# A change to a kernel

A Trainium2 kernel in raw Bass. Each change is traced through the code before it is run; then its result is given, and at the end why.

## The inputs

From the reference program:

~~~python
kernel_name = 'mk_sandwich_d1_jaxref_r8_8b7ca4'
~~~

The reference program's inputs, by name, type and shape:

~~~text
L0_attn_x: float32 [8, 512, 128]
L0_attn_w_qkv: float32 [192, 128]
L0_attn_w_proj: float32 [128, 128]
L0_attn_q_gain: float32 [16]
L0_ffn_centroids: float32 [8, 128]
L0_ffn_ln_g: float32 [8, 128]
L0_ffn_ln_b: float32 [8, 128]
L0_ffn_W1: float32 [8, 128, 512]
L0_ffn_b1: float32 [8, 512]
L0_ffn_W2: float32 [8, 512, 128]
L0_ffn_b2: float32 [8, 128]
~~~

## The kernel

This version passes the check below. Parts that the changes do not touch are left out, as marked.

~~~python
import concourse.bass as bass
from concourse import mybir
from contextlib import ExitStack
F32 = mybir.dt.float32
BF16 = mybir.dt.bfloat16
I32 = mybir.dt.int32
U32 = mybir.dt.uint32
ALU = mybir.AluOpType
ACT = mybir.ActivationFunctionType
AX = mybir.AxisListType
P = 128
BATCHES, SEQ, DIM = 8, 512, 128
HEADS, KV, HD = 16, 4, 8
REP = HEADS // KV
TB = SEQ // P
TILES = BATCHES * TB
QK = (HEADS + KV) * HD
QKV = QK + KV * HD
GROUP = 64
EXPERTS, FF = 8, 512
# ... lines 21 to 25 left out
PARTS = 3
Q_PART = [0, 1, 2, 0, 1, 0]
K_PART = [0, 0, 0, 1, 1, 2]
SHIFT_ROW = HD * len(Q_PART)
# ... lines 30 to 34 left out
ROW_X, ROW_U, ROW_R, ROW_ID, ROW = 0, DIM, 2 * DIM, 2 * DIM + 1, 2 * DIM + 2
TOKENS = BATCHES * SEQ
CAP = TOKENS + P
# ... lines 38 to 41 left out
T_ID, T_TRI, T_COS, T_SIN = 0, 128, 256, 256 + TB * QK
T_PREF = T_SIN + TB * QK
# ... lines 44 to 46 left out
DRAINED_BY = {"Y2": "dve", "P0": "act", "P1": "dve", "P2": "dve", "Y3": "dve", "O0": "act", "O1": "dve",
              "Y0": "dve", "P3": "dve", "P4": "dve", "O2": "act", "Y1": "dve", "O3": "dve", "O4": "dve"}
FULL = ["P0", "Y2", "P1", "P2", "Y3", "O0", "O1", "Y0", "P3", "P4", "O2", "Y1", "O3", "O4"]
PRO, FIRST, LOOP, LAST, END = range(5)
ORDER = {PRO: [s for s in FULL if s[0] == "P"],
         FIRST: [s for s in FULL if s[0] == "P" or s in ("Y0", "Y1")],
         LOOP: FULL,
         LAST: [s for s in FULL if s[0] != "P"],
         END: [s for s in FULL if s[0] == "O" or s in ("Y2", "Y3")]}
LOOPS = BATCHES - 2
MIXED = {PRO: 1, FIRST: 1, LOOP: LOOPS, LAST: 1, END: 1}
def base(per_phase, phase, i):
    done = sum(per_phase[p] * MIXED[p] for p in range(phase))
    return done + per_phase[phase] * (i - 1) if phase == LOOP else done
def counts(of):
    return {p: sum(1 for s in ORDER[p] if of(s)) for p in ORDER}
MISC = counts(lambda s: True)
BY = {e: counts(lambda s, e=e: DRAINED_BY[s] == e) for e in ("dve", "act")}
HEADS_IN = {PRO: 0, FIRST: HEADS, LOOP: HEADS, LAST: HEADS, END: 0}
PV_IN = {PRO: 0, FIRST: KV - 1, LOOP: KV, LAST: KV, END: 1}
YT_IN = {PRO: 0, FIRST: 2, LOOP: 4, LAST: 4, END: 2}
POST_IN = {PRO: 0, FIRST: 0, LOOP: 1, LAST: 1, END: 1}
PREP_IN = {PRO: 1, FIRST: 1, LOOP: 1, LAST: 0, END: 0}
def times(per_phase, n):
    return {p: per_phase[p] * n for p in per_phase}
def misc_value(phase, i, step):
    return base(MISC, phase, i) + ORDER[phase].index(step) + 1
def drained_value(phase, i, k):
    if k == 0:
        return "dve", base(BY["dve"], phase, i)
# ... lines 77 to 79 left out
    return e, base(BY[e], phase, i) + n
def sandwich(nc, x, w_qkv, w_proj, q_gain, centroids, ln_g, ln_b, W1, b1, W2, b2, tables, out):
# ... lines 82 to 84 left out
    with ctx:
        def sb(name, shape, dt=F32):
            return ctx.enter_context(nc.sbuf_tensor(name, shape, dt))
        def sem(name):
            return ctx.enter_context(nc.semaphore(name))
        table = sb("table", [P, T_ALL])
        ident = table[:, T_ID:T_ID + P]
        cos = table[:, T_COS:T_COS + TB * QK]
        sin = table[:, T_SIN:T_SIN + TB * QK]
# ... lines 94 to 100 stand in the diff
        w2 = sb("w2", [P, EXPERTS * FB * DIM])
        b2_all = sb("b2_all", [P, EXPERTS * DIM])
        b1_t = sb("b1_t", [P, EXPERTS * FB])
        g_t = sb("g_t", [P, EXPERTS])
        bb_t = sb("bb_t", [P, EXPERTS])
# ... lines 106 to 108 left out
        wt_qkv = sb("wt_qkv", [P, QKV])
        wt_proj = sb("wt_proj", [P, DIM])
        minus_half = sb("minus_half", [P, TILES])
        q_all = sb("q_all", [P, 2, HEADS, SEQ], BF16)
        q_op = q_all[0:KROWS]
        k_op = sb("k_op", [KROWS, 2, KV, SEQ], BF16)
# ... lines 115 to 125 stand in the diff
        rs = sb("rs", [P, TB, HEADS + KV])
        rs_t = sb("rs_t", [P, TB, HEADS + KV])
        big_f = sb("big_f", [1, 2])
        big_i = sb("big_i", [1, 1], I32)
        g_max = sb("g_max", [P, TB, HEADS])
        g_parts = sb("g_parts", [P, TB, PARTS, HEADS], BF16)
        g_turned = sb("g_turned", [PARTS * HEADS, SEQ], BF16)
        parts = sb("parts", [P, PARTS, TB, QK], BF16)
        k_parts = sb("k_parts", [P, TB, PARTS, KV * HD], BF16)
# ... lines 135 to 137 left out
        ya = sb("ya", [P, TB, HEADS, HD + 1])
        y_rl = sb("y_rl", [P, TB, HEADS])
        yn = sb("yn", [P, TB, HEADS, HD])
        ysq = sb("ysq", [P, TB, DIM])
        y_ms = sb("y_ms", [P, TB])
        ynt = sb("ynt", [P, SEQ])
        z = sb("z", [P, TB, DIM])
# ... lines 145 to 177 left out
        free = [x_all[:].rearrange("p a b -> p (a b)"),
# ... lines 179 to 205 left out
        ps = ctx.enter_context(nc.psum_tensor("ps", [P, 4096], F32))
        BANK = 512
        y_ps = ps[:, 6 * BANK:7 * BANK]
        misc_ps = ps[:, 7 * BANK:8 * BANK]
        passed = sem("passed")
        loaded_w = sem("loaded_w")
        loaded_x = sem("loaded_x")
        loaded_moe = sem("loaded_moe")
# ... lines 214 to 225 left out
        pv_done = sem("pv_done")
        yt_copied = sem("yt_copied")
        misc_ready = sem("misc_ready")
# ... lines 229 to 231 left out
        x_rstd_ready = sem("x_rstd_ready")
        qk_copied = sem("qk_copied")
        qk_sq = sem("qk_sq")
# ... lines 235 to 293 left out
        class Turn:
            def __init__(self, n, half, uses=None):
                self.n, self.half, self.at = n, half, half * STEP
                self.uses = n // 2 + 1 if uses is None else uses
            def later(self, by):
                return Turn(self.n + by, (self.half + by) % 2, self.uses + (self.half + by) // 2)
# ... lines 300 to 314 left out
        def sorted_loads(sp):
            def load(s):
                for t in range(STEP):
                    start = sp.value_load(starts_i[0:1, bass.ds(s.n * STEP + t, 1)], min_val=0,
                                          max_val=EXPERTS * CAP - P)
                    if not s.starts(2):
                        sp.wait_ge(srt_loaded[s.at + t], 16 * (s.uses - 1))
                    sp.dma_start(srt[:, bass.ds(s.n * STEP + t, 1), :].rearrange("p a c -> p (a c)"),
                                 rows[bass.ds(start, P), :]).then_inc(srt_loaded[s.at + t], 16)
            def body(s):
                if not is_last(s):
                    load(s.later(1))
                ex = experts_of(sp, s)
                for t in range(STEP):
                    if not s.starts(2):
                        sp.wait_ge(h_ps_ready, (s.n - 2) * STEP + t + 1)
                    sp.dma_start(w1_tile[:, s.at + t, :], w1[:, bass.ds(ex[t] * FF, FF)]
                                 ).then_inc(w1_moved[s.at + t], 16)
            load(Turn(0, 0))
            each_step(sp, body, ahead=1)
            for h in range(2):
                sp.wait_ge(stored[h], 16 * STEP * ((STEPS + 1 - h) // 2))
        YT_ORDER = {PRO: [], FIRST: [0, 1], LOOP: [2, 3, 0, 1], LAST: [2, 3, 0, 1], END: [2, 3]}
        def prev_y(phase, i, g):
            k = YT_ORDER[phase].index(g)
            if k:
                return misc_value(phase, i, f"Y{YT_ORDER[phase][k - 1]}")
            return base(MISC, phase, i)
        @block.sync
        def _(sp):
            x_v = x.rearrange("b (t p) d -> p (b t) d", p=P)
# ... lines 346 to 348 left out
            sp.dma_start(w_raw3[:, 0:3, :], wq_v).then_inc(loaded_w, 16)
            sp.dma_start(w_raw3[:, 3:5, :], wp_v).then_inc(loaded_w, 16)
            sp.dma_start(x_all[:, 0:TB, :], x_v[:, 0:TB, :]).then_inc(loaded_x, 16)
            sp.dma_start(table[:], tables).then_inc(loaded_t, 16)
            sp.dma_start(x_all[:, TB:2 * TB, :], x_v[:, TB:2 * TB, :]).then_inc(loaded_t, 16)
            sp.dma_start(gain[:], q_gain.unsqueeze(0).to_broadcast([P, HEADS])).then_inc(loaded_t, 16)
            sp.dma_start(rows8[0:EXPERTS, 0, :], centroids).then_inc(loaded_t, 16)
# ... lines 356 to 362 stand in the diff
                         W2.rearrange("e (c p) d -> p e c d", p=P)).then_inc(loaded_moe, 16)
            sp.dma_start(b2_all[:], b2.rearrange("e d -> (e d)").unsqueeze(0).to_broadcast([P, EXPERTS * DIM])
                         ).then_inc(loaded_moe, 16)
            big = gain_is_big(sp)
            def move(phase, i, half):
                if HEADS_IN[phase]:
                    with sp.If(big == 1):
                        hold(sp, guard_copied, i + 1)
                        sp.dma_start(q_op[SHIFT_ROW:SHIFT_ROW + PARTS, half, :, :], g_turned[:]
                                     ).then_inc(guard_loaded, 16)
                if not PREP_IN[phase]:
                    return
                sp.wait_ge(drained["dve"], base(BY["dve"], phase, i)
                           + sum(DRAINED_BY[s] == "dve" for s in ORDER[phase][:ORDER[phase].index("P4") + 1]))
                if phase == LOOP:
                    sp.wait_ge(scores_ready, base(HEADS_IN, phase, i))
                for n in range(len(Q_PART)):
                    sp.dma_start(q_op[HD * n:HD * n + HD, 1 - half, :, :], qt[:, Q_PART[n], :]
                                 ).then_inc(ops_loaded, 16)
                    sp.dma_start(k_op[HD * n:HD * n + HD, 1 - half, :, :],
                                 kt[32 * K_PART[n]:32 * K_PART[n] + 32, :]).then_inc(ops_loaded, 16)
            iterations(sp, move)
            sp.wait_ge(plan_ready, 1)
            for e in range(EXPERTS):
                first = sp.value_load(fill_i[0:1, e:e + 1], min_val=0, max_val=EXPERTS * CAP - P)
                sp.dma_start(rows[bass.ds(first, P), :], fill[:]).then_inc(filled, 16)
            sp.wait_ge(filled, 16 * EXPERTS)
            sp.wait_ge(scattered, 16 * TILES)
            sorted_loads(sp)
        def sorted_pool(pool):
            def add_bias(s):
                ex = experts_of(pool, s)
                for t in range(STEP):
# ... lines 396 to 398 left out
                    nc.gpsimd.tensor_tensor(ub[:, s.at + t, :].unsqueeze(1),
                                            srt[:, bass.ds(s.n * STEP + t, 1), ROW_U:ROW_U + DIM],
                                            b2_all[:, bass.ds(ex[t] * DIM, DIM)].unsqueeze(1), ALU.add
                                            ).then_inc(ub_ready, 1)
            def rstd(s):
                mine = y_rstd[:, s.at:s.at + STEP]
                hold(pool, y_var, s.n + 1)
                nc.gpsimd.tensor_scalar(mine, y_mv[:, s.at:s.at + STEP, 1], 1.0, LN_EPS, ALU.mult, ALU.add
# ... lines 407 to 409 left out
            def store(s):
                if not s.starts(2):
                    hold(pool, stored[s.half], 16 * STEP * (s.uses - 1))
# ... lines 413 to 416 left out
                for t in range(STEP):
                    hold(pool, res_ready, s.n * STEP + t + 1)
                    nc.gpsimd.indirect_dma_start(
                        out=out_rows, out_offset=bass.IndirectOffsetOnAxis(ap=ids[:, s.at + t:s.at + t + 1], axis=0),
                        in_=res[:, s.at + t, :], in_offset=None,
                        bounds_check=TOKENS - 1, oob_is_err=False).then_inc(stored[s.half], 16)
# ... lines 423 to 433 left out
        def _(pool):
            done = [0]
            def link(ins):
                done[0] += 1
                ins.then_inc(step_pool, 1)
            def settle():
                pool.wait_ge(step_pool, done[0])
            nc.gpsimd.memset(minus_half[:], -0.5).then_inc(pool_set, 1)
            nc.gpsimd.memset(k_op[:].rearrange("p a g s -> p (a g s)"), 1.0).then_inc(pool_set, 1)
            nc.gpsimd.memset(v_op[:], 0.0).then_inc(pool_set, 1)
            nc.gpsimd.memset(q_op.rearrange("p a g s -> p (a g s)").bitcast(U32), 0).then_inc(pool_set, 1)
            pool.wait_ge(pool_set, 4)
            nc.gpsimd.memset(v_op[:, :, :, :, HD:HD + 1], 1.0).then_inc(pool_set, 1)
            nc.gpsimd.iota(tok_all[:], pattern=[[P, TILES]], base=0,
# ... lines 448 to 450 left out
            def rsqrt(out_ap, in_ap, scale, eps, n, signal):
                link(nc.gpsimd.tensor_scalar(out_ap, in_ap, scale, eps, ALU.mult, ALU.add))
# ... lines 453 to 457 left out
            def body(phase, i, half):
                if phase == LOOP:
                    pool.sem_clear(step_pool)
                    done[0] = 0
                prep, post = PREP_IN[phase], POST_IN[phase]
                p_now = base(PREP_IN, phase, i) + 1
                o_now = base(POST_IN, phase, i) + 1
                def x_stats(n, lo, hi):
                    hold(pool, x_var, n)
                    rsqrt(x_rstd[:, lo:hi], x_mv[:, lo:hi, 1], 1.0, LN_EPS, hi - lo, x_rstd_ready)
                def mask(h):
                    n = base(HEADS_IN, phase, i) + h + 1
                    hold(pool, exp_done, n)
                    for first, step, blocks in DIAG:
                        a = probs[:, h % (2 * REP), first:first + P]
                        v = bass.AP(a.tensor, a.offset, [a.ap[0], [step, blocks], [1, P]])
                        nc.gpsimd.affine_select(out=v, in_=v, compare_op=ALU.is_ge, fill=0.0, base=0,
                                                pattern=[[0, blocks], [1, P]], channel_multiplier=-1
# ... lines 476 to 482 stand in the diff
                    nc.gpsimd.tensor_tensor(ysq[:], yv, yv, ALU.mult).then_inc(ysq_ready, 1)
                def rms_y():
                    hold(pool, y_ms_ready, o_now)
                    rsqrt(y_ms[:], y_ms[:], 1.0 / DIM, RMS_EPS, TB, y_rms)
                def rstd_z():
                    hold(pool, z_var, o_now)
                    rsqrt(z_rstd[:], z_mv[:, :, 1], 1.0, LN_EPS, TB, z_rstd_ready)
                def rstd_x2():
# ... lines 491 to 493 left out
                    link(nc.gpsimd.tensor_tensor(u_var[:], x2_rstd[:], x2_rstd[:], ALU.mult))
                    settle()
                    link(nc.gpsimd.tensor_tensor(u_var[:], u_var[:], x2_mv[:, :, 1], ALU.mult))
                    settle()
                    rsqrt(u_var[:], u_var[:], 1.0, LN_EPS, TB, u_rstd_ready)
                def scatter():
                    hold(pool, slot_ready, o_now)
                    for t in range(TB):
                        nc.gpsimd.indirect_dma_start(
                            out=rows, out_offset=bass.IndirectOffsetOnAxis(ap=slot[:, t:t + 1], axis=0),
                            in_=row_out[:, t, :], in_offset=None).then_inc(scattered, 16)
                if phase == PRO:
# ... lines 506 to 512 stand in the diff
                    if h in heads:
                        mask(h)
                    for f in side.get(h, []):
                        f()
            iterations(pool, body)
# ... lines 518 to 532 left out
        def _(act):
            def body(phase, i, half):
                def copy_y(g):
                    n = base(YT_IN, phase, i) + YT_ORDER[phase].index(g) + 1
                    act.wait_ge(pv_done, n)
                    if not (isinstance(n, int) and n == 1):
                        act.wait_ge(misc_ready, prev_y(phase, i, g))
                    nc.scalar.copy(yt[:], y_ps).then_inc(yt_copied, 1)
                def exp(h):
                    n = base(HEADS_IN, phase, i) + h
                    act.wait_ge(scores_ready, n + 1)
                    if h % REP == 0 and not (phase == FIRST and h < 2 * REP):
                        act.wait_ge(pv_done, (i * KV + h // REP) - 1)
# ... lines 546 to 548 left out
                def drain(step, dst):
                    act.wait_ge(misc_ready, misc_value(phase, i, step))
                    nc.scalar.copy(dst, misc_ps).then_inc(drained["act"], 1)
                for h in range(HEADS):
                    if h % REP == 0:
                        g = (h // REP - 2) % KV
                        if g in YT_ORDER[phase]:
# ... lines 556 to 562 stand in the diff
                    if h == 12 and POST_IN[phase]:
                        drain("O2", xnt[:])
            iterations(act, body)
            sorted_act(act)
        def sorted_pe(pe):
            pe.wait_ge(plan_ready, 1)
            def turn(s):
                if not s.starts(2):
                    pe.wait_ge(sxt_ready, (s.n - 1) * STEP)
                for t in range(STEP):
                    pe.wait_ge(sxn_ready, s.n * STEP + t + 1)
                    o = s.half * BANK + t * P
                    nc.tensor.transpose(ps[:, o:o + P], sxn[:, s.at + t, :], ident).then_inc(sxt_ps_ready, 1)
            def body(s):
# ... lines 577 to 589 left out
                for t in range(STEP):
# ... lines 591 to 593 left out
                    o = (5 + s.half) * BANK + t * P
                    for f in range(FB):
                        last = nc.tensor.matmul(ps[:, o:o + P], hid[:, s.at + t, f * P:(f + 1) * P],
                                                w2[:, bass.ds((ex[t] * FB + f) * DIM, DIM)],
# ... lines 598 to 602 left out
        def _(pe):
# ... lines 604 to 613 left out
            def guard(phase, i, half):
                hold(pe, ops_loaded, (i + 1) * 16 * 2 * len(Q_PART))
                if phase != FIRST:
                    hold(pe, exp_done, base(HEADS_IN, phase, i))
                with pe.Fori(0, KV) as g:
                    for r in range(REP):
                        for t in range(TB):
                            hold(pe, guard_read, (i * KV + g) * BLOCKS + r * TB + t + 1)
                            q_block = q_op[0:SHIFT_ROW, half, bass.ds(g * REP + r, 1), t * P:(t + 1) * P]
                            keys = k_op[0:SHIFT_ROW, half, bass.ds(g, 1), 0:P * (t + 1)]
# ... lines 624 to 633 left out
            def body(phase, i, half):
                def open_bank(step):
                    k = ORDER[phase].index(step)
                    if phase == PRO and k == 0:
# ... lines 638 to 653 left out
                def values(g, j):
# ... lines 655 to 669 left out
                    if j == TB - 1:
                        last.then_inc(pv_done, 1)
                def y_turn(g):
                    step = f"Y{g}"
                    open_bank(step)
                    pe.wait_ge(yt_copied, base(YT_IN, phase, i) + YT_ORDER[phase].index(g) + 1)
                    m = misc_ps
                    for t in range(TB):
                        last = nc.tensor.transpose(m[:, t * P:(t + 1) * P], yt[:, t * P:(t + 1) * P], ident)
                    last.then_inc(misc_ready, 1)
                def p_step(k):
                    step = f"P{k}"
                    open_bank(step)
                    m = misc_ps
                    n = base(PREP_IN, phase, i) + 1
# ... lines 685 to 688 left out
                    elif k in (1, 2):
                        if k == 1:
                            e = base(BY["act"], phase, i) + 1
                            pe.wait_ge(drained["act"], e)
                            if phase == PRO:
                                pe.wait_ge(wt_copied, 1)
                        for t in range(2):
                            tt = 2 * (k - 1) + t
                            last = nc.tensor.matmul(m[:, t * QKV:(t + 1) * QKV], xnt[:, tt * P:(tt + 1) * P],
                                                    wt_qkv[:], start=True, stop=True)
                    else:
# ... lines 700 to 702 left out
                        for c in range(2 if k == 3 else 1):
                            for t in range(TB):
                                o = (c * TB + t) * P
                                last = nc.tensor.transpose(mb[:, o:o + P], parts[:, c if k == 3 else 2, t, 0:P],
# ... lines 707 to 712 left out
                    last.then_inc(misc_ready, 1)
                def o_step(k):
                    step = f"O{k}"
                    open_bank(step)
                    m = misc_ps
                    n = base(POST_IN, phase, i) + 1
                    acts = base(BY["act"], phase, i) + PREP_IN[phase]
# ... lines 720 to 729 left out
                    elif k == 2:
                        pe.wait_ge(u_ready, n)
                        for t in range(TB):
                            last = nc.tensor.transpose(m[:, t * P:(t + 1) * P],
                                                       row_out[:, t, ROW_U:ROW_U + DIM], ident)
# ... lines 735 to 739 left out
                    else:
                        pe.wait_ge(onehot_ready, n)
                        for t in range(TB + 1):
                            o = m[:, t * EXPERTS:(t + 1) * EXPERTS]
                            for b in range(t):
                                last = nc.tensor.matmul(o, ones_b[:], onehot[:, b, :], start=(b == 0),
                                                        stop=(b == TB - 1))
# ... lines 747 to 755 stand in the diff
                    with pe.If(big == 1):
                        guard(phase, i, half)
                for h in range(HEADS):
                    if HEADS_IN[phase]:
                        scores(h)
                    g = h // REP - 1
                    if (phase in (LOOP, LAST)) or (phase == FIRST and g >= 0) or (phase == END and g < 0):
                        for j in segs.get(h % REP, []):
                            values(g, j)
                    for f, a in at_head.get(h, []):
                        name = {y_turn: "Y", p_step: "P", o_step: "O"}[f] + str(a)
# ... lines 767 to 770 left out
        def make_plan(dve, link, settle):
# ... lines 772 to 774 left out
            link(V.tensor_tensor(n_tok[0:1, :], region[0:1, :], bases, ALU.subtract))
            link(V.tensor_copy(fill_i[:], region[0:1, :]))
            settle()
            link(V.tensor_scalar(n_tiles[:], n_tok[0:1, :], float(P - 1), None, ALU.add))
# ... lines 779 to 787 left out
            link(V.tensor_tensor_scan(end_t[:], plan_ones, n_tiles[:], 0.0, ALU.mult, ALU.add))
            settle()
            start_t = plan_start
            link(V.tensor_tensor(start_t, end_t[:], n_tiles[:], ALU.subtract))
# ... lines 792 to 800 left out
            link(V.tensor_reduce(number, past[:, :, 1:EXPERTS], AX.X, ALU.add))
            local = plan_local
            full = [1, SORTED, EXPERTS]
            link(V.tensor_tensor(local, tiles.to_broadcast(full), start_t.unsqueeze(1).to_broadcast(full),
                                 ALU.subtract))
            settle()
            link(V.tensor_copy(experts_i[:].unsqueeze(2), number))
            link(V.tensor_scalar(local, local, float(P), None, ALU.mult))
# ... lines 809 to 811 left out
            link(V.tensor_tensor(local, local, bases.unsqueeze(1).to_broadcast(full), ALU.add))
            mine = plan_mine
            link(V.tensor_tensor(mine, past[:, :, 0:EXPERTS], past[:, :, 1:EXPERTS + 1], ALU.subtract))
            settle()
            link(V.tensor_tensor(local, local, mine, ALU.mult))
            settle()
            first = plan_first
            link(V.tensor_reduce(first, local, AX.X, ALU.add))
            settle()
            V.tensor_copy(starts_i[:].unsqueeze(2), first).then_inc(plan_ready, 1)
        def sorted_dve(dve):
            V = nc.vector
            dve.wait_ge(plan_ready, 1)
            def normed(s):
                for t in range(STEP):
# ... lines 827 to 830 left out
                    V.tensor_scalar(sxn[:, s.at + t, :].unsqueeze(1), srt[:, tile, ROW_U:ROW_U + DIM],
                                    srt[:, tile, ROW_R], None, ALU.mult).then_inc(sxn_ready, 1)
            def affine(s):
                ex = experts_of(dve, s)
                dve.wait_ge(sxt_ps_ready, (s.n + 1) * STEP)
                for t in range(STEP):
# ... lines 837 to 839 left out
                    V.tensor_scalar(sxt[:, s.at + t, :], ps[:, o:o + P], g_t[:, bass.ds(ex[t], 1)],
                                    bb_t[:, bass.ds(ex[t], 1)], ALU.mult, ALU.add).then_inc(sxt_ready, 1)
# ... lines 842 to 859 left out
            def results(s):
                dve.wait_ge(y_rstd_ready, s.n + 1)
                for t in range(STEP):
                    V.tensor_scalar(y_s[:, s.at + t, :], y_s[:, s.at + t, :], y_mv[:, s.at + t, 0:1],
                                    y_rstd[:, s.at + t:s.at + t + 1], ALU.subtract, ALU.mult).then_inc(y_normed, 1)
                for t in range(STEP):
                    dve.wait_ge(y_normed, s.n * STEP + t + 1)
                    if not s.starts(2):
                        dve.wait_ge(stored[s.half], 16 * STEP * (s.uses - 1))
                    V.tensor_tensor(res[:, s.at + t, :].unsqueeze(1), y_s[:, s.at + t, :].unsqueeze(1),
                                    srt[:, bass.ds(s.n * STEP + t, 1), 0:DIM], ALU.add).then_inc(res_ready, 1)
# ... lines 871 to 885 left out
        def _(dve):
            V = nc.vector
            done = [0]
            def link(ins):
                done[0] += 1
                ins.then_inc(step_dve, 1)
            def settle():
                dve.wait_ge(step_dve, done[0])
# ... lines 894 to 898 left out
            link(V.tensor_scalar(w_lo, w_f, -1.0, None, ALU.mult))
# ... lines 900 to 902 left out
            link(V.tensor_reduce(w_sc[:], w_q.rearrange("p (g c) -> p g c", c=GROUP), AX.X, ALU.add))
            settle()
            link(V.tensor_scalar(w_scb[:], w_sc[:], 1.0 / GROUP, None, ALU.mult))
# ... lines 906 to 908 left out
            link(V.tensor_scalar(w_th[:], w_sc[:], 257.0 / 512.0, None, ALU.mult))
# ... lines 910 to 918 left out
            link(V.tensor_tensor(w_q, w_q, w_lo, ALU.subtract))
            settle()
            link(V.tensor_tensor(wq3, wq3, sc3, ALU.mult))
            settle()
            link(V.tensor_tensor(w_t1[:], w_q, w_f, ALU.subtract))
            settle()
            link(V.tensor_tensor(w_bf[:], w_f, w_t1[:], ALU.add))
            settle()
            V.tensor_copy(w_f, w_bf[:]).then_inc(w_ready, 1)
            dve.wait_ge(loaded_t, 16 * 7)
# ... lines 929 to 934 stand in the diff
            settle()
            link(V.tensor_reduce(big_f[:, 0:1], rs_t[0:1, 0, 0:HEADS], AX.X, ALU.max))
            settle()
            link(V.tensor_scalar(big_f[:, 1:2], big_f[:, 0:1], GAIN_BOUND, None, ALU.is_gt))
            settle()
            V.tensor_copy(big_i[:], big_f[:, 1:2]).then_inc(gain_checked, 1)
            dve.sem_inc(guard_read, TB)
            link(V.tensor_scalar(gain[:], gain[:], float(HD) ** -0.5, None, ALU.mult))
# ... lines 943 to 946 left out
            link(V.tensor_copy(wt_qkv[:, P:QK].rearrange("p (d g) -> p g d", g=KV),
                               ps[:, P:QK].rearrange("p (g d) -> p g d", g=KV)))
            link(V.tensor_copy(wt_qkv[:, QK:QKV], ps[:, QK:QKV]))
            link(V.tensor_copy(wt_proj[:], ps[:, QKV:QKV + P]))
# ... lines 951 to 959 left out
            def guard(phase, i, half):
# ... lines 961 to 965 left out
                with dve.Fori(0, KV) as g:
                    dve.sem_clear(guard_step)
                    steps[0] = 0
                    for r in range(REP):
                        for t in range(TB):
                            hold(dve, guard_scores, (i * KV + g) * REP * TB + r * TB + t + 1)
                            diagonal = ps[:, t * BANK + t * P:t * BANK + t * P + P]
                            then(V.scalar_tensor_tensor(diagonal, table[:, T_TRI:T_TRI + P], -3.0e38, diagonal,
                                                        ALU.mult, ALU.add))
# ... lines 975 to 980 left out
                then(V.tensor_scalar(g_max[:], g_max[:], -1.0, None, ALU.mult))
                then(V.tensor_copy(g_parts[:, :, 0, :], g_max[:]))
                then(V.tensor_tensor(g_max[:], g_max[:], g_parts[:, :, 0, :], ALU.subtract))
                then(V.tensor_copy(g_parts[:, :, 1, :], g_max[:]))
                V.tensor_tensor(g_parts[:, :, 2, :], g_max[:], g_parts[:, :, 1, :], ALU.subtract
                                ).then_inc(guard_parts, 1)
                hold(dve, guard_turned, i + 1)
                if phase != FIRST:
# ... lines 989 to 991 left out
            def body(phase, i, half):
                if phase == LOOP:
                    dve.sem_clear(step_dve)
                    done[0] = 0
                prep, post = PREP_IN[phase], POST_IN[phase]
                p_now = base(PREP_IN, phase, i) + 1
                o_now = base(POST_IN, phase, i) + 1
                def ready(step):
                    dve.wait_ge(misc_ready, misc_value(phase, i, step))
                def x_stats(lo, hi):
                    for t in range(lo, hi):
                        link(V.bn_stats(stats[:, t, :], x_all[:, t, :]))
                    settle()
                    for t in range(lo, hi):
# ... lines 1006 to 1022 stand in the diff
                        if t < TB - 1:
                            link(ins)
                    ins.then_inc(xn_ready, 1)
                def drain_y(g):
                    ready(f"Y{g}")
                    src = misc_ps.rearrange("p (t h c) -> p t h c", t=TB, h=REP)[:, :, :, 0:HD + 1]
                    V.tensor_copy(ya[:, :, g * REP:(g + 1) * REP, :], src).then_inc(drained["dve"], 1)
# ... lines 1030 to 1041 stand in the diff
                        DRAINED_BY[s] == "dve" for s in ORDER[phase][:ORDER[phase].index("P2") + 1]))
                    V.memset(zstat[:, 0, 0:1], 0.0).then_inc(qk_copied, 1)
                    H = HEADS * HD // 2
                    K = KV * HD // 2
                    sin3 = sin.rearrange("p (t c) -> p t c", t=TB)
                    for a, b, n in ((0, H, H), (H, 0, H), (P, P + K, K), (P + K, P, K)):
                        link(V.tensor_tensor(swp[:, :, a:a + n], qk[:, :, b:b + n], sin3[:, :, a:a + n], ALU.mult))
                def sum_squares():
                    dve.wait_ge(qk_sq, p_now)
                    link(V.tensor_reduce(ss[:, :, 0:HEADS], sq[:, :, 0:P].rearrange("p t (d h) -> p t h d", h=HEADS),
                                         AX.X, ALU.add))
# ... lines 1053 to 1062 stand in the diff
                                         ALU.logical_shift_right))
                    settle()
                    link(V.tensor_scalar(rs[:].bitcast(I32), rs[:].bitcast(I32), -1, RSQRT_MAGIC,
                                         ALU.mult, ALU.add))
                def newton(n):
                    for _ in range(n):
                        settle()
                        link(V.scalar_tensor_tensor(rs_t[:], rs[:], -0.5, ss[:], ALU.mult, ALU.mult))
                        settle()
                        link(V.tensor_tensor(rs_t[:], rs_t[:], rs[:], ALU.mult))
                        settle()
                        link(V.scalar_tensor_tensor(rs[:], rs_t[:], 1.5, rs[:], ALU.add, ALU.mult))
                def scale_qk():
                    settle()
                    link(V.tensor_tensor(rs[:, :, 0:HEADS], rs[:, :, 0:HEADS],
                                         gain[:].unsqueeze(1).to_broadcast([P, TB, HEADS]), ALU.mult))
                    settle()
                    for t in range(TB):
                        link(V.tensor_tensor(qk[:, t, 0:P].rearrange("p (d h) -> p d h", h=HEADS),
                                             qk[:, t, 0:P].rearrange("p (d h) -> p d h", h=HEADS),
                                             rs[:, t, 0:HEADS].unsqueeze(1).to_broadcast([P, HD, HEADS]), ALU.mult))
                        link(V.tensor_tensor(qk[:, t, P:QK].rearrange("p (d g) -> p d g", g=KV),
                                             qk[:, t, P:QK].rearrange("p (d g) -> p d g", g=KV),
                                             rs[:, t, HEADS:].unsqueeze(1).to_broadcast([P, HD, KV]), ALU.mult))
                def split_parts():
# ... lines 1088 to 1101 stand in the diff
                def drain_parts(k):
                    step = f"P{k}"
                    ready(step)
                    if phase != PRO and k == 3:
                        dve.wait_ge(ops_loaded, (i + 1) * 16 * 2 * len(Q_PART))
                    src = misc_ps.bitcast(BF16)
                    if k == 3:
                        V.tensor_copy(qt[:, 0:2, :], src.rearrange("p (c s) -> p c s", c=2)
                                      ).then_inc(drained["dve"], 1)
                    else:
                        link(V.tensor_copy(qt[:, 2, :], src[:, 0:SEQ]))
                        V.tensor_copy(kt[:], src[0:KROWS, SEQ:2 * SEQ]).then_inc(drained["dve"], 1)
                def norm_y():
                    dve.wait_ge(drained["dve"], base(BY["dve"], phase, i) + sum(
                        DRAINED_BY[s] == "dve" for s in ORDER[phase][:ORDER[phase].index("Y3") + 1]))
                    link(V.reciprocal(y_rl[:], ya[:, :, :, HD]))
                    settle()
                    V.tensor_tensor(yn[:].rearrange("p t h d -> p (t h) d"),
                                    ya[:, :, :, 0:HD].rearrange("p t h d -> p (t h) d"),
                                    y_rl[:].rearrange("p t h -> p (t h)").unsqueeze(2)
                                    .to_broadcast([P, TB * HEADS, HD]), ALU.mult).then_inc(yn_ready, 1)
                def mean_y():
                    dve.wait_ge(ysq_ready, o_now)
                    V.tensor_reduce(y_ms[:], ysq[:], AX.X, ALU.add).then_inc(y_ms_ready, 1)
                def ln_stats(src, mv, signal):
                    for t in range(TB):
                        link(V.bn_stats(zstat[:, t, :], src(t)))
# ... lines 1129 to 1137 left out
                def drain_proj():
                    ready("O1")
                    dve.wait_ge(y_rms, o_now)
                    V.tensor_tensor(z[:], misc_ps.rearrange("p (t c) -> p t c", t=TB),
                                    y_ms[:].unsqueeze(2).to_broadcast([P, TB, DIM]), ALU.mult
                                    ).then_inc(drained["dve"], 1)
                    dve.wait_ge(drained["dve"], base(BY["dve"], phase, i) + sum(
                        DRAINED_BY[s] == "dve" for s in ORDER[phase][:ORDER[phase].index("O1") + 1]))
                    ln_stats(lambda t: z[:, t, :], z_mv, z_var)
                def residual():
                    dve.wait_ge(z_rstd_ready, o_now)
                    for t in range(TB):
                        link(V.tensor_scalar(z[:, t, :], z[:, t, :], z_mv[:, t, 0:1], z_rstd[:, t:t + 1],
                                             ALU.subtract, ALU.mult))
# ... lines 1152 to 1154 left out
                    link(V.tensor_tensor(row_out[:, :, 0:DIM], x_all[:, bass.ds((i - 1) * TB, TB), :], z[:],
                                         ALU.add))
# ... lines 1157 to 1159 left out
                    ln_stats(lambda t: rows_of(t, 0, DIM), x2_mv, x2_var)
                def make_u():
                    dve.wait_ge(x2_rstd_ready, o_now)
                    for t in range(TB):
                        ins = V.tensor_scalar(rows_of(t, ROW_U, ROW_U + DIM), rows_of(t, 0, DIM),
                                              x2_mv[:, t, 0:1], x2_rstd[:, t:t + 1], ALU.subtract, ALU.mult)
# ... lines 1166 to 1168 left out
                def choose():
                    ready("O3")
                    lg = misc_ps[:, 0:TB * EXPERTS].rearrange("p (t e) -> p t e", t=TB)
# ... lines 1172 to 1175 left out
                    dve.wait_ge(drained["dve"], base(BY["dve"], phase, i) + sum(
                        DRAINED_BY[s] == "dve" for s in ORDER[phase][:ORDER[phase].index("O3") + 1]))
                    link(V.tensor_tensor(lg_eq[:], lg_eq[:], table[:, T_PREF:T_PREF + EXPERTS].unsqueeze(1)
                                         .to_broadcast([P, TB, EXPERTS]), ALU.mult))
# ... lines 1180 to 1184 left out
                def place():
                    ready("O4")
                    m = misc_ps
                    link(V.tensor_tensor(slot8[:], m[:, 0:TB * EXPERTS].rearrange("p (t e) -> p t e", t=TB),
                                         region[:].unsqueeze(1).to_broadcast([P, TB, EXPERTS]), ALU.add))
                    settle()
                    V.tensor_tensor(region[:], region[:], m[:, TB * EXPERTS:(TB + 1) * EXPERTS],
                                    ALU.add).then_inc(drained["dve"], 1)
                    link(V.tensor_tensor(slot8[:], slot8[:], onehot[:], ALU.mult))
                    settle()
                    link(V.tensor_reduce(slot_f[:], slot8[:], AX.X, ALU.add))
                    dve.wait_ge(u_rstd_ready, o_now)
                    link(V.tensor_copy(row_out[:, :, ROW_R:ROW_R + 1], u_var[:].unsqueeze(2)))
                    settle()
                    V.tensor_copy(slot[:], slot_f[:]).then_inc(slot_ready, 1)
# ... lines 1200 to 1214 stand in the diff
                        guard(phase, i, half)
# ... lines 1216 to 1225 stand in the diff
            sorted_dve(dve)
def tables_of_shapes():
    import numpy as np
    t = np.zeros((P, T_ALL), np.float32)
    t[:, T_ID:T_ID + P] = np.eye(P)
    t[:, T_TRI:T_TRI + P] = np.triu(np.ones((P, P)), 1)
    inv = (1.0 / np.float32(10000.0) ** (np.arange(0, HD, 2, dtype=np.float32) / np.float32(HD))).astype(np.float32)
    ang = np.outer(np.arange(SEQ, dtype=np.float32), inv).astype(np.float32)
    c, s = np.cos(ang.astype(np.float64)), np.sin(ang.astype(np.float64))
    c = np.concatenate([c, c], 1).astype(np.float32)
    s = np.concatenate([s, -s], 1).astype(np.float32)
    for name, tab in ((T_COS, c), (T_SIN, s)):
        q = np.repeat(tab, HEADS, axis=1)
        k = np.repeat(tab, KV, axis=1)
        both = np.concatenate([q, k], 1).reshape(TB, P, QK).transpose(1, 0, 2)
        t[:, name:name + TB * QK] = both.reshape(P, TB * QK)
# ... lines 1242 to 1247 left out
def kernel(**inputs):
# ... lines 1249 to 1259 left out
    args.append(nc.dram_tensor("out", (BATCHES, SEQ, DIM), F32, kind="ExternalOutput").ap())
# ... lines 1261 to 1263 left out
~~~

## The check

Each version is built for the chip and then run in the instruction-level simulator with its race detector on. The run must end, and the outputs must be finite and agree with the reference within bounds. A version can fail by a data race, a semaphore race, a deadlock, NaN or inf, wrong values, a read of memory that it has not written, or a refusal by the build. The simulator fills memory that was never written with NaN and refuses most reads of bytes that still belong to an earlier tile.

## Change 1, to the kernel above

~~~diff
--- before.py
+++ after.py
@@ -94,7 +94,8 @@
         ident_b = sb("ident_b", [P, P], BF16)
         tri_b = sb("tri_b", [P, P], BF16)
         ones_b = sb("ones_b", [P, P], BF16)
-        x_all = sb("x_all", [P, TILES, DIM])
+        PAD = TILES + TB
+        x_all = sb("x_all", [P, PAD, DIM])
         tok_all = sb("tok_all", [P, TILES], I32)
         row_out = sb("row_out", [P, TB, ROW])
         w1 = sb("w1", [P, EXPERTS * FF])
@@ -115,11 +116,12 @@
         v_op = sb("v_op", [P, 2, TB, KV, 32])
         probs = sb("probs", [P, 2 * REP, SCORES])
         stats = sb("stats", [P, TILES, 6])
-        x_mv = sb("x_mv", [P, TILES, 2])
-        x_rstd = sb("x_rstd", [P, TILES])
+        x_mv = sb("x_mv", [P, PAD, 2])
+        x_rstd = sb("x_rstd", [P, PAD])
         xn = sb("xn", [P, TB, DIM])
         xnt = sb("xnt", [P, SEQ])
-        qk = sb("qk", [P, TB, QK])
+        qkv = sb("qkv", [P, TB, QKV])
+        qk = qkv[:, :, 0:QK]
         sq = sb("sq", [P, TB, QK])
         swp = sb("swp", [P, TB, QK])
         ss = sb("ss", [P, TB, HEADS + KV])
@@ -356,7 +358,7 @@
             sp.dma_start(rows8[0:EXPERTS, 1, :], ln_g).then_inc(loaded_t, 16)
             sp.dma_start(rows8[0:EXPERTS, 2, :], ln_b).then_inc(loaded_t, 16)
             sp.dma_start(rows8[:, 3, :], b1.rearrange("e (f p) -> (e f) p", p=P)).then_inc(loaded_t, 16)
-            sp.dma_start(x_all[:, 2 * TB:, :], x_v[:, 2 * TB:, :]).then_inc(loaded_moe, 16)
+            sp.dma_start(x_all[:, 2 * TB:TILES, :], x_v[:, 2 * TB:, :]).then_inc(loaded_moe, 16)
             sp.dma_start(w1[:].rearrange("p (e f) -> p e f", e=EXPERTS),
                          W1.rearrange("e d f -> d e f")).then_inc(loaded_moe, 16)
             sp.dma_start(w2[:].rearrange("p (e c d) -> p e c d", e=EXPERTS, c=FB),
@@ -476,7 +478,7 @@
                                                 ).then_inc(masked, 1)
                 def square_qk():
                     hold(pool, qk_copied, p_now)
-                    nc.gpsimd.tensor_tensor(sq[:], qk[:], qk[:], ALU.mult).then_inc(qk_sq, 1)
+                    nc.gpsimd.tensor_tensor(sq[:], qk, qk, ALU.mult).then_inc(qk_sq, 1)
                 def square_y():
                     hold(pool, yn_ready, o_now)
                     yv = yn[:].rearrange("p t h d -> p t (h d)")
@@ -506,7 +508,7 @@
                     x_stats(1, 0, 2 * TB)
                 heads = range(HEADS) if HEADS_IN[phase] else []
                 side = {3: [square_qk] * prep, 6: [square_y] * post, 7: [rms_y] * post, 9: [rstd_z] * post,
-                        11: [rstd_x2] * post, 15: [scatter] * post}
+                        12: [rstd_x2] * post, 15: [scatter] * post}
                 if phase == FIRST:
                     side[13] = [lambda: x_stats(2, 2 * TB, TILES)]
                 for h in range(HEADS):
@@ -556,7 +558,7 @@
                             copy_y(g)
                     if HEADS_IN[phase]:
                         exp(h)
-                    if h == 1 and PREP_IN[phase]:
+                    if h == 0 and PREP_IN[phase]:
                         drain("P0", xnt[:])
                     if h == 7 and POST_IN[phase]:
                         drain("O0", ynt[:])
@@ -747,9 +749,9 @@
                             if t < TB:
                                 last = nc.tensor.matmul(o, tri_b[:], onehot[:, t, :], start=(t == 0), stop=True)
                     last.then_inc(misc_ready, 1)
-                at_head = {0: [(p_step, 0)], 1: [(y_turn, 2)], 2: [(p_step, 1)], 3: [(p_step, 2)],
+                at_head = {0: [(p_step, 0)], 1: [(y_turn, 2), (p_step, 1)], 3: [(p_step, 2)],
                            5: [(y_turn, 3)], 6: [(o_step, 0)], 8: [(o_step, 1)], 9: [(y_turn, 0)],
-                           11: [(p_step, 3)], 12: [(p_step, 4)], 13: [(o_step, 2), (y_turn, 1)],
+                           10: [(p_step, 3)], 11: [(p_step, 4)], 13: [(o_step, 2), (y_turn, 1)],
                            14: [(o_step, 3)], 15: [(o_step, 4)]}
                 segs = {1: [0], 2: [1], 3: [2, 3]}
                 if HEADS_IN[phase]:
@@ -929,6 +931,9 @@
             link(V.tensor_copy(ident_b[:], ident))
             link(V.tensor_copy(tri_b[:], table[:, T_TRI:T_TRI + P]))
             link(V.memset(ones_b[:], 1.0))
+            link(V.memset(x_all[:, TILES:, :], 0.0))
+            link(V.memset(x_mv[:, TILES:, :], 0.0))
+            link(V.memset(x_rstd[:, TILES:], 0.0))
             link(V.tensor_scalar(rs_t[0:1, 0, 0:HEADS], gain[0:1, :], -1.0, None, ALU.mult))
             settle()
             link(V.tensor_tensor(rs_t[0:1, 0, 0:HEADS], rs_t[0:1, 0, 0:HEADS], gain[0:1, :], ALU.max))
@@ -1006,17 +1011,15 @@
                         link(V.bn_aggr(x_mv[:, t, :], stats[:, t, :]))
                     settle()
                     V.memset(zstat[:, 0, 0:1], 0.0).then_inc(x_var, 1)
-                def norm_x():
-                    if phase == PRO:
-                        dve.wait_ge(loaded_x, 16)
-                        x_stats(0, 2 * TB)
-                        dve.wait_ge(x_rstd_ready, 1)
-                    if phase == LOOP:
+                def norm_x(batch, first=False):
+                    if phase == FIRST:
+                        dve.wait_ge(loaded_moe, 64)
+                        x_stats(2 * TB, TILES)
                         dve.wait_ge(x_rstd_ready, 2)
-                    if phase != PRO:
-                        dve.wait_ge(misc_ready, base(MISC, phase, i))
+                    if not first:
+                        dve.wait_ge(misc_ready, misc_value(phase, i, "P0"))
                     for t in range(TB):
-                        tile = (i + 1) * TB + t
+                        tile = batch * TB + t
                         ins = V.tensor_scalar(xn[:, t, :].unsqueeze(1), x_all[:, bass.ds(tile, 1), :],
                                               x_mv[:, bass.ds(tile, 1), 0], x_rstd[:, bass.ds(tile, 1)],
                                               ALU.subtract, ALU.mult)
@@ -1030,12 +1033,14 @@
                 def drain_qkv(k):
                     step = f"P{k}"
                     ready(step)
-                    src = misc_ps[:, 0:2 * QKV].rearrange("p (t c) -> p t c", t=2)
-                    t0 = 2 * (k - 1)
-                    link(V.tensor_copy(qk[:, t0:t0 + 2, :], src[:, :, 0:QK]))
-                    V.tensor_copy(v_op[:, 1 - half, t0:t0 + 2, :, 0:HD],
-                                  src[:, :, QK:QKV].rearrange("p t (g d) -> p t g d", g=KV)
+                    V.tensor_copy(qkv[:, 2 * (k - 1):2 * k, :],
+                                  misc_ps[:, 0:2 * QKV].rearrange("p (t c) -> p t c", t=2)
                                   ).then_inc(drained["dve"], 1)
+                def place_v():
+                    if phase >= LOOP:
+                        dve.wait_ge(pv_done, i * KV)
+                    link(V.tensor_copy(v_op[:, 1 - half, :, :, 0:HD],
+                                       qkv[:, :, QK:QKV].rearrange("p t (g d) -> p t g d", g=KV)))
                 def after_qkv():
                     settle()
                     dve.wait_ge(drained["dve"], base(BY["dve"], phase, i) + sum(
@@ -1053,10 +1058,10 @@
                     link(V.tensor_reduce(ss[:, :, HEADS:], sq[:, :, P:QK].rearrange("p t (d g) -> p t g d", g=KV),
                                          AX.X, ALU.add))
                     settle()
-                    link(V.tensor_tensor(qk[:], qk[:], cos.rearrange("p (t c) -> p t c", t=TB), ALU.mult))
+                    link(V.tensor_tensor(qk, qk, cos.rearrange("p (t c) -> p t c", t=TB), ALU.mult))
                     settle()
                     link(V.tensor_scalar(ss[:], ss[:], 1.0 / HD, RMS_EPS, ALU.mult, ALU.add))
-                    link(V.tensor_tensor(qk[:], qk[:], swp[:], ALU.add))
+                    link(V.tensor_tensor(qk, qk, swp[:], ALU.add))
                 def first_root():
                     settle()
                     link(V.tensor_scalar(rs[:].bitcast(I32), ss[:].bitcast(I32), 1, None,
@@ -1088,14 +1093,14 @@
                     settle()
                     if phase != PRO:
                         dve.wait_ge(misc_ready, base(MISC, phase, i))
-                    link(V.tensor_copy(parts[:, 0], qk[:]))
-                    settle()
-                    link(V.tensor_tensor(qk[:], qk[:], parts[:, 0], ALU.subtract))
+                    link(V.tensor_copy(parts[:, 0], qk))
+                    settle()
+                    link(V.tensor_tensor(qk, qk, parts[:, 0], ALU.subtract))
                 def split_rest():
                     settle()
-                    link(V.tensor_copy(parts[:, 1], qk[:]))
-                    settle()
-                    link(V.tensor_tensor(parts[:, 2], qk[:], parts[:, 1], ALU.subtract))
+                    link(V.tensor_copy(parts[:, 1], qk))
+                    settle()
+                    link(V.tensor_tensor(parts[:, 2], qk, parts[:, 1], ALU.subtract))
                     settle()
                     V.tensor_copy(k_parts[:].rearrange("p t c k -> p c t k"), parts[:, :, :, P:QK]
                                   ).then_inc(parts_ready, 1)
@@ -1200,15 +1205,21 @@
                     dve.wait_ge(drained["dve"], base(BY["dve"], phase, i) + BY["dve"][phase])
                     hold(dve, slot_ready, o_now)
                 ends = FIRST <= phase <= LAST
-                turns = [(norm_x, prep), (lambda: drain_y(2), phase >= LOOP),
+                if phase == PRO:
+                    dve.wait_ge(loaded_x, 16)
+                    x_stats(0, 2 * TB)
+                    dve.wait_ge(x_rstd_ready, 1)
+                    norm_x(0, first=True)
+                ends = FIRST <= phase <= LAST
+                turns = [(lambda: drain_y(2), phase >= LOOP),
                          (lambda: drain_qkv(1), prep), (lambda: drain_qkv(2), prep), (after_qkv, prep),
-                         (lambda: drain_y(3), phase >= LOOP), (norm_y, post),
+                         (lambda: drain_y(3), phase >= LOOP), (norm_y, post), (place_v, prep),
                          (sum_squares, prep), (mean_y, post), (first_root, prep), (lambda: newton(1), prep),
                          (drain_proj, post), (lambda: newton(2), prep), (scale_qk, prep),
-                         (lambda: drain_y(0), ends),
-                         (residual, post), (split_parts, prep), (make_u, post), (split_rest, prep),
-                         (lambda: drain_parts(3), prep), (lambda: drain_parts(4), prep),
-                         (lambda: drain_y(1), ends),
+                         (split_parts, prep), (split_rest, prep),
+                         (lambda: drain_y(0), ends), (residual, post),
+                         (lambda: drain_parts(3), prep), (lambda: drain_parts(4), prep), (make_u, post),
+                         (lambda: norm_x(i + 2), prep), (lambda: drain_y(1), ends),
                          (choose, post), (place, post)]
                 if HEADS_IN[phase]:
                     with dve.If(big == 1):
@@ -1216,10 +1227,7 @@
                 for f, on in turns:
                     if on:
                         f()
-                if phase == FIRST:
-                    dve.wait_ge(loaded_moe, 64)
-                    x_stats(2 * TB, TILES)
-                if phase == LOOP:
+                if phase in (FIRST, LOOP):
                     settle()
             iterations(dve, body)
             make_plan(dve, link, settle)
~~~

### Trace

1. Hunks in order.
- `x_all` grows to `PAD = TILES + TB = 36` tiles.
- `x_mv` and `x_rstd` grow to 36 entries. `qk` becomes a view of columns 0:160 of the new `qkv` [P, 4, 192].
- The third x DMA is bounded to tiles 8:32.
- Pool `square_qk` reads the view. `rstd_x2` moves from head 11 to 12.
- ACT drains P0 at h 0 instead of 1.
- PE moves P1 to head 1, P3 to 10, P4 to 11 (bank 7).
- DVE setup zeroes the pads.
- `norm_x(batch, first)` gets new waits and indices, and takes the FIRST x statistics.
- `drain_qkv` makes one copy. New `place_v` writes `v_op` behind `pv_done`.
- `qk[:]` becomes `qk` in the arithmetic.
- DVE `turns` are reordered and the FIRST tail block is removed. The tail `settle()` now stands for FIRST and LOOP.

2. Range of the batch index. The old tile was `(i + 1) * TB + t`, so PRO has i = -1, FIRST 0, LOOP 1..6. PRO now norms batch 0 and, through `i + 2`, batch 1. FIRST norms batch 2. LOOP i=1 norms 3, i=3 norms 5, i=6 norms 8, which is tiles 32..35 of 36. Who writes those? `V.memset(x_all[:, TILES:, :], 0.0)` and the two memsets beside it, with `settle()` after them, before the body. The value is (0-0)*0 = 0, in bounds and finite. The x DMA ends at tile 32, as its source does, so its shapes match and it misses the pad.

3. Count of `xn_ready`. PRO adds 2, FIRST 1, LOOP 6, so 9 against 8 P0 steps. Preparation number n is 1 in PRO, 2 in FIRST, 3 in LOOP i=1, and the n-th increment belongs to batch n-1. The ninth is surplus. P0's own wait is left out. Can `xn` be overwritten early? `if not first: dve.wait_ge(misc_ready, misc_value(phase, i, "P0"))` puts each write behind the P0 that read the previous contents. In PRO that is `misc_ready` 1.

4. Inputs of `norm_x`. PRO waits `loaded_x` 16 and, in setup, `loaded_t` 16*7, which covers tiles 0..7. `x_rstd_ready` 1 covers both batches. FIRST waits `loaded_moe` 64, and the four DMAs x, w1, w2, b2 give 64. It then runs `x_stats(2 * TB, TILES)` and waits `x_rstd_ready` 2.

5. Can that last wait hang? Pool does `x_stats(2, ...)` at head 13 after `mask(13)`, so it needs scores(13) and exp(13). PE issues scores(13) before Y1. PE's misc steps before it are P0, P1, P2, Y0, P3, P4, and DVE drains P3 and P4 before `norm_x`. ACT at h 12 does `copy_y(1)`, needing `pv_done` from group 1 (finished at head 11) and `misc_ready` of Y0. Neither waits for Y1's drain. `x_var` 2 is raised by DVE before it blocks. No cycle.

6. Order of the misc bank. PE now gives P0, Y2, P1, P2, Y3, O0, O1, Y0, P3, P4, O2, Y1, O3, O4, exactly `FULL`. DVE drains Y2, P1, P2, Y3, O1, Y0, P3, P4, Y1, O3, O4, the same order as `DRAINED_BY` entries marked dve. ACT keeps P0, O0, O2. The counts in `base(BY...)` still name the intended steps.

7. ACT drain at h 0. It blocks exp(1) until `misc_ready` for P0. PE issues P0 after scores(0), needing the previous O4 drained by DVE and xn from the previous iteration. Neither needs exp(1). P1 at head 1 waits `drained["act"]`, raised at ACT h 0. Y2 before it needs `copy_y(2)`, also at ACT h 0. Is `xnt` overwritten while O3 reads it? P0 follows O3 on PE; the Trainium skill's page on TensorE says matmuls complete in program order, so P0's `misc_ready` covers that read.

8. DVE against Pool in LOOP. `residual` waits for `z_rstd_ready`, Pool head 9. PE can stand at P4 in head 11 meanwhile, with scores(9) already issued. After P4's drain, `make_u` waits for Pool head 12, needing exp(12). exp(12) waits `pv_done` 4i+2, reached at head 11, and scores(12), issued after P4. ACT drains O2 only after exp(12); O2 waits `u_ready` at PE head 13. The chain exp(12), mask(12), `rstd_x2`, `make_u`, O2, drain O2 has no back edge. P3 at head 10 needs `split_rest` and Y0's drain, and `split_rest` stands before both `drain_y(0)` and `residual`.

9. `place_v` overwriting. It writes `v_op[:, 1 - half]`, which the last group of batch i-1 reads at heads 1..3. `pv_done` is 3 after FIRST. LOOP i=1 reaches 4 at head 3, i=3 reaches 12, i=6 reaches 24, equal to `i * KV`. The wait covers all four segments and comes after Y3 in DVE order, so it cannot stop P1 or P2. FIRST writes the half no batch has used. Ordering after the Pool memsets in PRO lies in setup lines left out.

10. `place_v` readers. The copy now raises only `step_dve`, not `drained`. Is PE ordered after it? Later `settle()` calls wait for that count before P4's final copy to `kt`. SP waits for P4's `drained`, then raises `ops_loaded`. The scores wait is among the left-out lines; `guard` shows the intended count, 16*12*(i+1). PE's next P0 also opens the bank behind DVE drains later than P4 (O4, or P4 itself after PRO), at head 0, before any value segment of that batch. The old DVE-to-PE ordering is thus replaced by a completed one.

11. Reads of `qkv`. VectorE same-engine read-after-write needs a semaphore, by the Trainium skill's VectorE page. `after_qkv` waits for `drained` through P2, covering both `qkv` copies before rotation and `place_v`. V columns 160:192 are not touched by the later qk arithmetic. The next iteration's overwrite is behind `qk_sq` and the `settle()` calls in `split_rest`. The PSUM read is fp32, one tensor input, and 2*192 = 384 columns, inside the bank. `qk` is already an access pattern, and `qk[:, t, 0:P]` still splits contiguous columns. Pool reads SBUF only.

12. Other moved reads. `parts` is rewritten behind `misc_ready >= base(MISC, phase, i)`, after the old P3 and P4. `qt` is rewritten behind the previous `ops_loaded`. `step_dve` is cleared in LOOP only after `settle()` in FIRST or LOOP, which includes the linked `norm_x` instructions. The `free` list after `x_all` is left out; a use of `qk` there cannot be judged. SBUF grows by about 2.6 KB per partition; the total cannot be formed.

13. No fault follows from the printed lines. The riskiest new access is `place_v`'s write into the half still used by the old batch, closed by `dve.wait_ge(pv_done, i * KV)`; next is the FIRST wait on `x_rstd_ready` 2, closed by the drains placed before it. The remaining risk is in left-out lines, chiefly buffer aliases and space. The forecast is that the version passes.

Verdict before the run: it passes the check (chance of passing: 84 in 100).

### Result

The version passed the check.

## Why change 1 passed

A near version failed with a data race:

~~~text
RaceCondition: Single-core race (core 0)
WRITE(v_op) without proper synchronization with prior op READ(v_op) which is PE instruction #207, but this WRITE is only synchronized with PE instructions through #199.
Prior Instruction I-4163 :  PE Matmult out=[dt.float32@ps_set+396416:[[4096, 32], [1, 384]]] in=[dt.float32@probs_set+9472:[[10240, 128], [1, 384]], dt.float32@v_op_set+224:[[1024, 128], [1, 32]]] start_tensor_calc=False stop_tensor_calc=False tile_size=(128, 32) tile_position=(0, 96) 
Current Instruction I-7649 : DVE TensorCopy out=[dt.float32@v_op_set:[[1024, 128], [32, 8], [1, 8]]] in=[dt.float32@ps_set+3744:[[4096, 128], [192, 2], [1, 32]]]  update:S[drained_dve]++1
~~~

From that version to this one (the hunks that bear on the fault; 3 others are left out):

~~~diff
--- before.py
+++ after.py
@@ -121,5 +121,6 @@
         xn = sb("xn", [P, TB, DIM])
         xnt = sb("xnt", [P, SEQ])
-        qk = sb("qk", [P, TB, QK])
+        qkv = sb("qkv", [P, TB, QKV])
+        qk = qkv[:, :, 0:QK]
         sq = sb("sq", [P, TB, QK])
         swp = sb("swp", [P, TB, QK])
@@ -1033,10 +1034,12 @@
                     step = f"P{k}"
                     ready(step)
-                    src = misc_ps[:, 0:2 * QKV].rearrange("p (t c) -> p t c", t=2)
-                    t0 = 2 * (k - 1)
-                    link(V.tensor_copy(qk[:, t0:t0 + 2, :], src[:, :, 0:QK]))
-                    V.tensor_copy(v_op[:, 1 - half, t0:t0 + 2, :, 0:HD],
-                                  src[:, :, QK:QKV].rearrange("p t (g d) -> p t g d", g=KV)
+                    V.tensor_copy(qkv[:, 2 * (k - 1):2 * k, :],
+                                  misc_ps[:, 0:2 * QKV].rearrange("p (t c) -> p t c", t=2)
                                   ).then_inc(drained["dve"], 1)
+                def place_v():
+                    if phase >= LOOP:
+                        dve.wait_ge(pv_done, i * KV)
+                    link(V.tensor_copy(v_op[:, 1 - half, :, :, 0:HD],
+                                       qkv[:, :, QK:QKV].rearrange("p t (g d) -> p t g d", g=KV)))
                 def after_qkv():
                     settle()
@@ -1211,5 +1214,5 @@
                 turns = [(lambda: drain_y(2), phase >= LOOP),
                          (lambda: drain_qkv(1), prep), (lambda: drain_qkv(2), prep), (after_qkv, prep),
-                         (lambda: drain_y(3), phase >= LOOP), (norm_y, post),
+                         (lambda: drain_y(3), phase >= LOOP), (norm_y, post), (place_v, prep),
                          (sum_squares, prep), (mean_y, post), (first_root, prep), (lambda: newton(1), prep),
                          (drain_proj, post), (lambda: newton(2), prep), (scale_qk, prep),
~~~

Moving P1 to head 1 leaves `v_op` most exposed. The last value group of the old batch runs at heads 1 to 3, by `segs = {1: [0], 2: [1], 3: [2, 3]}`, so its segment 1 comes after P1 on PE. The near version had the same PE order, but `drain_qkv` copied straight into `v_op[:, 1 - half, t0:t0 + 2, :, 0:HD]` once P1 was ready.

The message names that pair. The read at `v_op_set+224` is half 0, block 1, group 3 (128 + 96). The write starts at `v_op_set` and covers blocks 0 and 1 of that half. Its source `ps_set+3744` is 7*512 + 160, the V columns of bank 7. DVE had synchronized only through PE #199, and the read is #207.

Here `drain_qkv` fills only `qkv`. `place_v` writes `v_op` later, behind `dve.wait_ge(pv_done, i * KV)`: 4 at i=1 and 24 at i=6, each reached at head 3. Its turn also follows `drain_y(3)`, whose `ready("Y3")` waits for a PE step at head 5, so the order is covered twice. In the kernel before change 1, P1 stood at head 2, after segments 0 and 1. The deciding rule, from the message, is that a write must be synchronized with the earlier read; the counts come from the code.

The trace in hindsight. The forecast was right. Step 9 decided it: it found the old group's reads at heads 1 to 3 and recounted `pv_done` as 4, 12 and 24. It did not add that the turn after Y3's drain already gives the same order.

Step 10 is false in "PE's next P0 also opens the bank": `ORDER[LAST]` has no P0, and its first step is Y2 at head 1, still before that batch's own values, whose first segment is at head 5. Its "(O4, or P4 itself after PRO)" misses FIRST, whose last drain is Y1. Step 7's "the previous O4" has the same gap: by `ORDER`, the step before FIRST's P0 is P4, and the one before the P0 of LOOP i=1 is Y1; neither drain needs exp(1) of the new iteration, so its conclusion stands.

Steps 3, 9, 10 and 12 leaned on left-out lines: P0's wait, the setup order, the scores wait, `free` and the space total. The pass settles these for the build and the simulator only; a chip was not run.

To carry over. When a matmul step is moved earlier on PE, check whether the drain it releases writes a buffer that value segments later in PE order still read, and which wait on those segments' completion stands before that write.
